# A change to a kernel

A Trainium2 kernel in raw Bass. Each change is traced through the code before it is run; then its result is given, and at the end why.

## The inputs

From the reference program:

~~~python
kernel_name = 'mk_decoder_preln_d2_seqx_r8_6a805e'
~~~

The reference program's inputs, by name, type and shape:

~~~text
x: float32 [16, 128, 256]
ctx_2048: float32 [16, 128, 256]
mask_BxSx4224_bf0: bool [16, 128, 528]
L0_attn_wq: float32 [2048, 256]
L0_attn_bq: float32 [2048]
L0_attn_wk: float32 [2048, 256]
L0_attn_bk: float32 [2048]
L0_attn_wv: float32 [2048, 256]
L0_attn_bv: float32 [2048]
L0_attn_wo: float32 [256, 2048]
L0_attn_bo: float32 [256]
L0_attn_ln_g: float32 [256]
L0_attn_ln_b: float32 [256]
L0_xattn_Wh: float32 [2, 128, 128]
L0_xattn_wg_w: float32 [256, 256]
L0_xattn_wo_w: float32 [256, 256]
L0_xattn_gn_gamma: float32 [256]
L0_xattn_gn_beta: float32 [256]
L0_ffn_ln_gamma: float32 [256]
L0_ffn_ln_beta: float32 [256]
L0_ffn_spline_bases: float32 [64, 4, 16]
L0_ffn_spline_slopes: float32 [64, 4, 16]
L0_ffn_output_scale: float32 [64]
L1_attn_w_qkv: float32 [768, 256]
L1_attn_w_out: float32 [256, 256]
L1_xattn_wq: float32 [256, 256]
L1_xattn_wk: float32 [256, 256]
L1_xattn_wv: float32 [256, 256]
L1_xattn_wo: float32 [256, 256]
L1_ffn_sw1: float32 [128, 256]
L1_ffn_swg: float32 [128, 256]
L1_ffn_sw2: float32 [256, 128]
L1_ffn_rw1: float32 [16, 128, 64]
L1_ffn_rwg: float32 [16, 128, 64]
L1_ffn_rw2: float32 [16, 64, 128]
L1_ffn_Wg: float32 [16, 256]
L1_ffn_Wdown: float32 [64, 256]
L1_ffn_Wup: float32 [256, 64]
L1_ffn_biases: float32 [16]
~~~

## The kernel

This version passes the check below. Parts that the changes do not touch are left out, as marked.

~~~python
import numpy as np
import concourse.bass as bass
from concourse import mybir
from concourse.alu_op_type import AluOpType as ALU
from contextlib import ExitStack
F32 = mybir.dt.float32
F32R = mybir.dt.float32r
BF16 = mybir.dt.bfloat16
ACT = mybir.ActivationFunctionType
AX = mybir.AxisListType
B, S, D = 16, 128, 256
KD = D // 128
# ... lines 13 to 17 left out
def wait(eng, sem, value):
    if isinstance(value, int) and value <= 0:
        return
    eng.wait_ge(sem, value)
def matmul3(nc, out, lhs, rhs, first, last):
    (lh, ll), (rh, rl) = lhs, rhs
    nc.tensor.matmul(out, lh, rl, start=first, stop=False)
    nc.tensor.matmul(out, ll, rh, start=False, stop=False)
    return nc.tensor.matmul(out, lh, rh, start=False, stop=last)
# ... lines 27 to 60 left out
        banks = ctx.enter_context(nc.psum_tensor("banks", [128, 8, 512], F32))
        bank = [banks[:, i, :] for i in range(8)]
# ... lines 63 to 87 left out
    for ins in (lambda: nc.vector.tensor_tensor(square, rstd, rstd, ALU.mult),
                lambda: nc.vector.tensor_tensor(square, square, tmp[:, 4, :], ALU.mult),
                lambda: nc.vector.tensor_scalar(var_eps, square, 1.0 / D, float(eps), ALU.mult, ALU.add)):
# ... lines 91 to 100 left out
def phase_attn0(nc, a, sem, sb_, bank, X, ident, mean, var_eps, rstd, minus_half, stats, ln_tmp, xT_even, ret_in, out_bias, ret_loaded, WV, ctx, ret_V):
    local = ExitStack()
    with local:
# ... lines 104 to 122 left out
        ident_b = sb("ident_b", [128, 128], BF16)
# ... lines 124 to 151 left out
        rstd_ready = sem("rstd_ready")
# ... lines 153 to 166 left out
        exps_done = sem("exps_done")
# ... lines 168 to 181 left out
        QK, V_, SC, PO, OUT, XB = bank[0:2], bank[2], bank[3], bank[4], bank[5:7], bank[7]
# ... lines 183 to 219 left out
        with nc.Block() as block:
# ... lines 221 to 282 left out
            def _(act):
# ... lines 284 to 301 left out
                def round_xT(g):
                    act.wait_ge(xT_evacuated, GROUP * g + GROUP)
                    if g == 1:
                        act.wait_ge(weights_split, len(ITEMS))
                    wait(act, projected[1], HEADS0 * (g - 1))
                    wait(act, v_projected, HEADS0 * (g - 1))
                    nc.scalar.activation(xT_of[g % 2][:, 0], xT_full[:], ACT.Copy).then_inc(xT_rounded, KD)
# ... lines 309 to 360 left out
            def _(dve):
# ... lines 362 to 374 left out
                def normalise(b):
                    dve.wait_ge(rstd_ready, 1 if b < GROUP else 3)
                    if b >= GROUP:
                        dve.wait_ge(x_transposed, b)
                    dst = V[:, 1, b, 0:D] if b < GROUP else xn[:]
                    nc.vector.tensor_scalar(dst, batch(X, b), one(mean, b), one(rstd12, b), ALU.subtract, ALU.mult).then_inc(xn_ready, 1)
# ... lines 381 to 386 left out
                def split_xT(g):
                    for k in (range(KD) if g == 0 else (slice(0, KD),)):
                        dve.wait_ge(xT_rounded, k + 1 if g == 0 else KD * g + KD)
                        nc.vector.tensor_tensor(xT_of[g % 2][:, 1, k], xT_full[:, k], xT_of[g % 2][:, 0, k].bitcast(F32), ALU.subtract).then_inc(xT_split, 1 if g == 0 else KD)
# ... lines 391 to 411 left out
                def step(s, r, g):
# ... lines 413 to 434 left out
                    if live(u, STEPS):
                        dve.wait_ge(exps_done, u + 1)
# ... lines 437 to 465 left out
                nc.vector.tensor_copy(ident_b[:], ident[:]).then_inc(consts_made, 1)
# ... lines 467 to 469 left out
            def _(pe):
# ... lines 471 to 478 left out
                def project_v(s, r, g, quad, i):
# ... lines 480 to 486 left out
                    for k in range(KD):
                        ins = matmul3(nc, V_[:], (xT_hi[:, k, i * S:(i + 1) * S], xT_lo[:, k, i * S:(i + 1) * S]), (WH[2][:, k, cols], WL[2][:, k, cols]),
                                      first=(k == 0), last=(k == KD - 1))
                    ins.then_inc(v_projected, 1)
                def project(s, r, g):
# ... lines 492 to 495 left out
                    for w in range(2):
# ... lines 497 to 499 left out
                        for k in range(KD):
                            ins = matmul3(nc, QK[w][:], (WH[w][:, k, cols], WL[w][:, k, cols]), (xT_hi[:, k, :], xT_lo[:, k, :]),
                                          first=(k == 0), last=(k == KD - 1))
# ... lines 503 to 520 left out
                def score(u, p):
                    for w in range(2):
                        pe.wait_ge(roped_sum[w], u + 1)
                    wait(pe, exps_done, u)
# ... lines 525 to 593 left out
def phase_retention(nc, a, sem, sb_, bank, X, ident, mean, var_eps, rstd, minus_half, stats, ln_tmp, banks, ret_in, out_bias, ret_loaded, ahead, ahead_loaded, kept, free_attn0, V):
    local = ExitStack()
    with local:
        def sb(name, shape, dt=F32):
            return sb_(name, shape, dt, local)
        H_, GROUP, NG, PAIRS = 2, 4, B // 4, B // 2
# ... lines 600 to 638 left out
        stat = sem("ret_stat")
        rstd_ready = sem("ret_rstd_ready")
# ... lines 641 to 662 left out
        with nc.Block() as block:
# ... lines 664 to 670 left out
            def _(pool):
                pool.wait_ge(stat, GROUP + 7)
                nc.gpsimd.tensor_tensor(rstd[:, LAST], var_eps[:, LAST], minus_half[:, LAST], ALU.pow).then_inc(rstd_ready, 1)
# ... lines 674 to 680 left out
            def _(act):
                def round_w(i):
                    nc.scalar.activation(flat(w_hi[:, i]), flat(w_in[:, i]), ACT.Copy).then_inc(w_rounded, 1)
                def round_xT(g):
                    act.wait_ge(x_transposed, g + 1)
                    wait(act, gate_made, 2 * (g - 1))
                    if g == 0:
                        nc.scalar.activation(xT_hi[:, 0, 0], XB[:, 0], ACT.Copy).then_inc(first_hi_ready, 1)
                        nc.scalar.activation(xT_hi[:, 0, 1], XB[:, 1], ACT.Copy).then_inc(xT_hi_ready, 1)
                    else:
                        nc.scalar.activation(xT_hi[:, g % 2], XB, ACT.Copy).then_inc(xT_hi_ready, 1)
# ... lines 692 to 695 left out
                def take_O(p):
                    act.wait_ge(mixed, p + 1)
                    nc.scalar.activation(flat(pair(O, p)), MIX[p % 4], ACT.Copy).then_inc(O_ready, 1)
# ... lines 699 to 704 left out
                nc.scalar.activation(flat(G_hi[:]), VB[:, 0:256], ACT.Copy).then_inc(G_rounded, 1)
# ... lines 706 to 714 left out
                def take_out(p):
                    act.wait_ge(wo_done, p + 1)
                    nc.scalar.activation(flat(pair(X, p)), WOB[p % 2], ACT.Copy).then_inc(added, 1)
# ... lines 718 to 723 left out
            def _(dve):
                TT_, TS, STT = nc.vector.tensor_tensor, nc.vector.tensor_scalar, nc.vector.scalar_tensor_tensor
                def normalise(g):
                    wait(dve, x_transposed, g)
                    if g * GROUP >= EARLY:
                        dve.wait_ge(rstd_ready, 1)
                    for i in range(GROUP):
                        b = GROUP * g + i
                        TS(xn[:, i, :], X[:, b, :], mean[:, b:b + 1], rstd[:, b:b + 1], ALU.subtract, ALU.mult).then_inc(xn_ready, 1)
# ... lines 733 to 736 left out
                def add_out_bias():
# ... lines 738 to 742 left out
                    for b in range(EARLY, B):
                        nc.vector.bn_stats(stats[:, b, :], X[:, b, :]).then_inc(stat, 1)
                def split_xT(g):
                    if g == 0:
                        dve.wait_ge(first_hi_ready, 1)
                        TT_(xT_lo[:, 0, 0], XB[:, 0], xT_hi[:, 0, 0].bitcast(F32), ALU.subtract).then_inc(first_lo_ready, 1)
                        dve.wait_ge(xT_hi_ready, 1)
                        TT_(xT_lo[:, 0, 1], XB[:, 1], xT_hi[:, 0, 1].bitcast(F32), ALU.subtract).then_inc(xT_lo_ready, 1)
                    else:
                        dve.wait_ge(xT_hi_ready, g + 1)
                        TT_(xT_lo[:, g % 2], XB, xT_hi[:, g % 2].bitcast(F32), ALU.subtract).then_inc(xT_lo_ready, 1)
                def split_w(i):
                    dve.wait_ge(w_rounded, i + 1)
                    TT_(flat(w_lo[:, i]), flat(w_in[:, i]), flat(w_hi[:, i]).bitcast(F32), ALU.subtract).then_inc(w_split, 1)
# ... lines 757 to 788 left out
                TT_(flat(G_lo[:]), VB[:, 0:256], flat(G_hi[:]).bitcast(F32), ALU.subtract).then_inc(G_split, 1)
# ... lines 790 to 794 left out
                for g in range(NG):
# ... lines 796 to 802 left out
                    if g == NG - 1:
                        dve.wait_ge(scored, NG)
                        TT_(flat(AT[:]), SB[:, 0:256], decay, ALU.mult).then_inc(AT_ready, 1)
                        dve.wait_ge(AT_ready, 1)
                        STT(flat(AT[:]), flat(AT[:]), -1.0, flat(AT[:]), ALU.mult, ALU.max).then_inc(AT_ready, 1)
                        dve.wait_ge(AT_ready, 2)
                        TS(flat(AT[:]), flat(AT[:]), 1.0, None, ALU.max).then_inc(AT_ready, 1)
                    take_gate(2 * g + 1)
                    if g == 0:
                        dve.wait_ge(stat, GROUP)
                        n = finish_stats(nc, dve, stat, GROUP, stats[:, LAST, :], mean[:, LAST], var_eps[:, LAST], ln_tmp[:, :, LAST], LN_EPS)
                        split_w(1)
                        dve.wait_ge(stat, n)
# ... lines 816 to 836 left out
            def _(pe):
# ... lines 838 to 852 left out
                def project_gate(p):
# ... lines 854 to 857 left out
                    for b in (2 * p, 2 * p + 1):
                        g, toks = b // GROUP, slice(b % GROUP * S, (b % GROUP + 1) * S)
                        for k in range(KD):
                            ins = matmul3(nc, GATE[p % 2][:, b % 2 * D:(b % 2 + 1) * D], (xT_hi[:, g % 2, k, toks], xT_lo[:, g % 2, k, toks]),
                                          (w_hi[:, 0, k, :], w_lo[:, 0, k, :]), first=(k == 0), last=(k == KD - 1))
# ... lines 863 to 884 left out
                def project_out(p):
                    wait(pe, added, p - 1)
                    nc.tensor.matmul(WOB[p % 2], ident[:], flat(pair(X, p)), start=True, stop=False)
                    pe.wait_ge(wyT_lo_ready, p + 1)
                    for j in range(2):
                        for k in range(KD):
                            at = slice((2 * k + j) * 128, (2 * k + j + 1) * 128)
                            ins = matmul3(nc, WOB[p % 2][:, j * D:(j + 1) * D], (xT_hi[:, p % 2, 0, at], xT_lo[:, p % 2, 0, at]), (w_hi[:, 1, k, :], w_lo[:, 1, k, :]),
                                          first=False, last=(k == KD - 1 and j == 1))
# ... lines 894 to 923 left out
def flat(ap):
    return ap.rearrange("p h n -> p (h n)")
# ... lines 926 to 941 left out
def phase_spline(nc, a, sem, sb_, bank, X, ident, mean, var_eps, rstd, minus_half, stats, ln_tmp, banks, w, kept, ahead_loaded, n_ahead):
    local = ExitStack()
    with local:
# ... lines 945 to 963 left out
        part = sb("sp_part", [128, 128], BF16)
# ... lines 965 to 985 left out
        stat = sem("sp_stat")
        rstd12_ready = sem("sp_rstd12_ready")
        rstd_ready = sem("sp_rstd_ready")
# ... lines 989 to 1029 left out
        with nc.Block() as block:
            @block.gpsimd
            def _(pool):
                pool.wait_ge(stat, 8)
                nc.gpsimd.tensor_tensor(rstd12[:, LATE], var12[:, LATE], minus_half[:, LATE], ALU.pow).then_inc(rstd12_ready, 1)
                nc.gpsimd.tensor_tensor(rstd[:, LATE], var_eps[:, LATE], minus_half[:, LATE], ALU.pow).then_inc(rstd_ready, 1)
# ... lines 1036 to 1038 left out
            def _(act):
# ... lines 1040 to 1044 left out
                def round_vo():
                    act.wait_ge(vo_projected, 1)
                    nc.scalar.activation(flat(kept["cr_vo_hi"][:]), bank[0], ACT.Copy).then_inc(vo_rounded, 1)
# ... lines 1048 to 1053 left out
                def take_hot(g):
                    act.wait_ge(hot_transposed, g + 1)
                    nc.scalar.activation(flat(hotT[:, GROUP * g:GROUP * (g + 1), :]), bank[g][0:NT, :], ACT.Copy).then_inc(hotT_ready, 1)
                def take_hot_b(g):
                    act.wait_ge(hotT_ready, g + 1)
                    nc.scalar.activation(flat(hotT_b[:, GROUP * g:GROUP * (g + 1), :]), flat(hotT[:, GROUP * g:GROUP * (g + 1), :]), ACT.Copy).then_inc(hotT_b_ready, 1)
                def make_off(i):
                    nc.scalar.activation(off[:, half(i), :], hot[:, half(i), :], ACT.Identity, bias=big[:], scale=-BIG).then_inc(off_ready, 1)
                def take_found(p):
                    act.wait_ge(looked_up, p + 1)
                    nc.scalar.activation(flat(found[:, 2 * p:2 * p + 2, :]), bank[4 + 2 * (p // 4) + p % 2][:, 0:2 * TABW], ACT.Copy).then_inc(found_ready, 1)
# ... lines 1065 to 1094 left out
                for p in range(B // 2):
                    act.wait_ge(ctx_projected, p + 1)
                    nc.scalar.activation(flat(kept["ctx_out"][:, 2 * p:2 * p + 2, :]), bank[CTX_BANKS[p]], ACT.Copy).then_inc(ctx_out_ready, 1)
            @block.vector
            def _(dve):
# ... lines 1100 to 1105 left out
                def normalise(g):
                    for b in range(GROUP * g, GROUP * (g + 1)):
                        TS(XN[:, b, :], X[:, b, :], mean[:, b:b + 1], rstd12[:, b:b + 1], ALU.subtract, ALU.mult).then_inc(xn_ready, 1)
                dve.wait_ge(ahead_loaded, n_ahead)
                reduce(slope_sum[:], slopes_in[:], AX.X, ALU.add).then_inc(slopes_summed, 1)
                normalise(0)
                nc.vector.memset(part[:], 1.0 / 128).then_inc(consts_made, 1)
# ... lines 1113 to 1116 left out
                normalise(1)
                n = finish_stats(nc, dve, stat, 0, stats[:, LATE, :], mean[:, LATE], var_eps[:, LATE], ln_tmp[:, :, LATE], LN_EPS)
                TS(var12[:, LATE], ln_tmp[:, 4, LATE], (1.0 + LN_EPS) / D, LN_EPS * LN_EPS, ALU.mult, ALU.add).then_inc(stat, 1)
                normalise(2)
                dve.wait_ge(rstd12_ready, 1)
                dve.wait_ge(stat, n)
                normalise(3)
# ... lines 1124 to 1148 left out
                dve.wait_ge(rstd_ready, 1)
# ... lines 1150 to 1155 left out
                TT(flat(kept["cr_vo_lo"][:]), bank[0], flat(kept["cr_vo_hi"][:]).bitcast(F32), ALU.subtract).then_inc(vo_split, 1)
# ... lines 1157 to 1211 left out
            def _(pe):
# ... lines 1213 to 1223 left out
                def score_tiles(g):
                    pe.wait_ge(signs_ready, KD * (g + 1))
                    for i in range(GROUP):
                        dst = bank[4 + g][:, i * NS:(i + 1) * NS]
                        nc.tensor.matmul(dst, part[:], rank[:], start=True, stop=False)
# ... lines 1229 to 1288 left out
def phase_window(nc, a, sem, sb_, bank, X, ident, mean, var_eps, rstd, minus_half, stats, ln_tmp, banks, w, kept, ahead_loaded, n_ahead):
    local = ExitStack()
    with local:
        def sb(name, shape, dt=F32):
            return sb_(name, shape, dt, local)
        NH, DH = 16, 16
        PAIRS, TICKS = B // 2, 2 * B
        CROSS = 2
        cr_xT_hi, cr_xT_lo, cr_qT, cr_kT, cr_V = kept["front"]["cr_xT_hi"], kept["front"]["cr_xT_lo"], kept["cr_qT"], kept["cr_kT"], kept["cr_V"]
        DONE, HALF = 2, B // 2
        scale = 1.0 / DH ** 0.5
        qk_hi, qk_lo, w_hi, w_lo = kept["win_qk_hi"], kept["win_qk_lo"], kept["win_w_hi"], kept["win_w_lo"]
        band_f, parity = w["win_band_in"], w["win_parity"]
        band = sb("win_band", [128, 4, 128], BF16)
        ident_b = sb("win_ident_b", [128, 128], BF16)
# ... lines 1304 to 1312 left out
        P = kept["front"]["win_P"]
        PT = sb("win_PT", [128, 2, 4, 128])
        oT_hi = sb("win_oT_hi", [128, 2, 2, 128], F32R)
        oT_lo = sb("win_oT_lo", [128, 2, 2, 128], F32R)
# ... lines 1317 to 1322 stand in the diff
        V_cleared = sem("win_V_cleared")
        scattered = sem("win_scattered")
        stat = sem("win_stat")
        next_stat = sem("win_next_stat")
        next_rstd = sem("win_next_rstd")
        rstd_ready = sem("win_rstd_ready")
# ... lines 1329 to 1336 left out
        q_lo_ready = sem("win_q_lo_ready")
        k_hi_ready = sem("win_k_hi_ready")
        k_lo_ready = sem("win_k_lo_ready")
        V_ready = sem("win_V_ready")
        scored = sem("win_scored")
        max_found = sem("win_max_found")
        exps_done = sem("win_exps_done")
# ... lines 1344 to 1356 left out
        PREP, SC, PTB, OT = bank[0:2], bank[2:6], bank[6], bank[7]
        wide = lambda ap: ap.rearrange("p k b n -> p (k b n)")
        halves = lambda ap: ap.rearrange("p (a n) -> p a n", a=2)
        with nc.Block() as block:
            @block.gpsimd
# ... lines 1362 to 1378 stand in the diff
                        pool.wait_ge(next_stat, HALF + 7)
                        power(slice(0, HALF)).then_inc(next_rstd, 1)
                    if 8 <= h < 16:
                        which, k = h // 2 % 2, h % 2
# ... lines 1383 to 1389 left out
            def _(act):
                def round_xT(i):
                    act.wait_ge(x_transposed, i + 1)
                    if i < PAIRS:
                        wait(act, v_projected, i)
                    dst = xT_hi[:] if i < PAIRS else cr_xT_hi[:, i - PAIRS]
                    nc.scalar.activation(wide(dst), PREP[i % 2], ACT.Copy).then_inc(xT_hi_ready, 1)
                def round_q(i):
                    act.wait_ge(q_projected, i + 1)
                    if i >= PAIRS:
                        nc.scalar.activation(wide(cr_qT[:, i - PAIRS]), PREP[(i + 1) % 2], ACT.Copy, scale=1.0 / D ** 0.5).then_inc(cross_q_ready, 1)
                        return
                    wait(act, scored, 4 * (i - 1))
                    nc.scalar.activation(wide(q_hi[:, i % 2]), PREP[(i + 1) % 2], ACT.Copy, scale=scale).then_inc(q_hi_ready, 1)
                def round_k(i):
                    act.wait_ge(k_projected, i + 1)
                    if i >= PAIRS:
                        nc.scalar.activation(wide(cr_kT[:, i - PAIRS]), PREP[i % 2], ACT.Copy).then_inc(cross_k_ready, 1)
                        return
                    wait(act, scored, 4 * (i - 1))
                    for par in range(2):
                        nc.scalar.activation(k_hi[:, i % 2, :, :, par, :].rearrange("p k b n -> p (k b) n"),
                                             PREP[i % 2].rearrange("p (k n) -> p k n", n=128), ACT.Copy,
                                             scale=parity[:, par:par + 1]).then_inc(k_hi_ready, 1)
                def take_v(i):
                    act.wait_ge(v_projected, i + 1)
                    if i >= PAIRS:
# ... lines 1417 to 1424 stand in the diff
                def exps(h, s):
                    act.wait_ge(max_found, h + 1)
                    wait(act, p_transposed, 2 * (h - 2) + s + 1)
                    for i in range(4):
                        at = 4 * s + i
                        ins = nc.scalar.activation(P[:, h % 2, s, i, :], SC[2 * (h % 2) + s][:, i * 128:(i + 1) * 128], ACT.Exp,
                                                   bias=neg_max[:, h % 2, at:at + 1], accum_out=exp_sum[:, h % 2, at:at + 1])
                    ins.then_inc(exps_done, 1)
                def round_oT(i):
                    act.wait_ge(weighed, 8 * i + 8)
                    wait(act, out_projected, i)
                    nc.scalar.activation(oT_hi[:].rearrange("p c b n -> p b c n"), OT.rearrange("p (b c n) -> p b c n", b=2, c=2), ACT.Copy).then_inc(oT_hi_ready, 1)
                round_xT(0)
                nc.scalar.activation(band[:], band_f[:].rearrange("p (a n) -> p a n", a=1).broadcast_to([128, 4, 128]), ACT.Copy).then_inc(consts_made, 1)
# ... lines 1439 to 1453 stand in the diff
                    if p == 2 and m >= 1:
                        round_oT(m - 1)
                    if h < TICKS:
                        exps(h, 0)
            @block.vector
            def _(dve):
                def finish_batch(b):
                    scatter(nc, dve, scattered, 2 * (b - DONE) + 1, X, kept["sp_hot"], kept["sp_delta"], spread[:, b % 2:b % 2 + 1, :], slice(b, b + 1)).then_inc(scattered, 1)
                    dve.wait_ge(scattered, 2 * (b - DONE) + 2)
                    nc.vector.bn_stats(stats[:, b, :], X[:, b, :]).then_inc(stat, 1)
# ... lines 1464 to 1466 left out
                def finish_part(part):
                    finish_norms(PARTS[part], stat_done[part] - 7, stat)
                def normalise(i):
                    if i < PAIRS:
                        wait(dve, rstd_ready, (0, 1, 2, 2, 3, 3, 4, 4)[i])
                    else:
                        dve.wait_ge(next_rstd, 1)
                    wait(dve, x_transposed, i)
                    for j in range(2):
                        b = 2 * (i % PAIRS) + j
                        nc.vector.tensor_scalar(xn[:, j, :], X[:, b, :], mean[:, b:b + 1], rstd[:, b:b + 1], ALU.subtract, ALU.mult).then_inc(xn_ready, 1)
                def split_xT(i):
                    dve.wait_ge(xT_hi_ready, i + 1)
                    hi, lo = (xT_hi[:], xT_lo[:]) if i < PAIRS else (cr_xT_hi[:, i - PAIRS], cr_xT_lo[:, i - PAIRS])
                    nc.vector.tensor_tensor(wide(lo), PREP[i % 2], wide(hi).bitcast(F32), ALU.subtract).then_inc(xT_lo_ready, 1)
                def split_q(i):
                    dve.wait_ge(q_hi_ready, i + 1)
# ... lines 1484 to 1491 stand in the diff
                                                       ALU.mult, ALU.subtract).then_inc(k_lo_ready, 1)
                def find_max(h):
                    dve.wait_ge(scored, h + 1)
                    at = 2 + 2 * (h % 2)
                    nc.vector.tensor_reduce(neg_max[:, h % 2, :], banks[:, at:at + 2, :].rearrange("p a (h n) -> p (a h) n", n=128), AX.X, ALU.max,
                                            negate=True).then_inc(max_found, 1)
                def invert(h, s):
                    dve.wait_ge(exps_done, 2 * h + s + 1)
                    nc.vector.reciprocal(inv[:, h % 2, 4 * s:4 * s + 4], exp_sum[:, h % 2, 4 * s:4 * s + 4]).then_inc(inv_ready, 1)
                def take_PT(h, s):
                    dve.wait_ge(p_transposed, 2 * h + s + 1)
                    wait(dve, weighed, 2 * (h - 1) + s + 1)
                    nc.vector.tensor_copy(flat(PT[:, s]), PTB).then_inc(PT_ready, 1)
                def split_oT(i):
                    dve.wait_ge(oT_hi_ready, i + 1)
                    nc.vector.tensor_tensor(oT_lo[:].rearrange("p c b n -> p b c n"), OT.rearrange("p (b c n) -> p b c n", b=2, c=2),
                                            oT_hi[:].rearrange("p c b n -> p b c n").bitcast(F32), ALU.subtract).then_inc(oT_lo_ready, 1)
                def add_out(i):
                    dve.wait_ge(out_projected, i + 1)
                    rows = X[:, 2 * i:2 * i + 2, :].rearrange("p b n -> p (b n)")
                    nc.vector.tensor_tensor(rows, PREP[i % 2], rows, ALU.add).then_inc(added, 1)
                def restat(i):
                    dve.wait_ge(added, i + 1)
                    for b in (2 * i, 2 * i + 1):
                        nc.vector.bn_stats(stats[:, b, :], X[:, b, :]).then_inc(next_stat, 1)
                normalise(0)
                finish_batch(2)
# ... lines 1519 to 1540 stand in the diff
                        invert(h - 1, 1)
                    if p == 2:
                        if m + 1 < PAIRS:
                            split_q(m + 1)
                        if 0 <= m - 1 < PAIRS:
                            split_oT(m - 1)
                    if p == 3 and m + 1 < PAIRS:
                        split_k(m + 1)
                    if p == 0 and 0 <= m - 2 < PAIRS:
# ... lines 1550 to 1571 stand in the diff
                            ins = nc.tensor.transpose(PREP[i % 2][:, at:at + 128], xn[:, j, k * 128:(k + 1) * 128], ident[:])
                    ins.then_inc(x_transposed, 1)
                def project_qk(i, which):
                    dst = PREP[(i + 1 - which) % 2]
                    for c in range(KD):
                        cols = slice(which * D + c * 128, which * D + (c + 1) * 128)
                        for k in range(KD):
                            if i < PAIRS:
                                weight, x = (qk_hi[:, k, cols], qk_lo[:, k, cols]), (xT_hi[:, k], xT_lo[:, k])
                            else:
                                part = slice(c * 128, (c + 1) * 128)
                                weight, x = (kept["cr_qk_hi"][:, which, k, part], kept["cr_qk_lo"][:, which, k, part]), (cr_xT_hi[:, i - PAIRS, k], cr_xT_lo[:, i - PAIRS, k])
                            ins = matmul3(nc, dst[:, c * D:(c + 1) * D], weight, tuple(part.rearrange("p b n -> p (b n)") for part in x),
                                          first=(k == 0), last=(k == KD - 1))
# ... lines 1586 to 1590 left out
                    if i == PAIRS:
                        pe.wait_ge(cross_split, 4)
                    project_qk(i, 0).then_inc(q_projected, 1)
                def project_k(i):
# ... lines 1595 to 1603 stand in the diff
                            if i < PAIRS:
# ... lines 1605 to 1611 stand in the diff
                    wait(pe, k_lo_ready, min(2 * i + 6, 2 * PAIRS))
                    wait(pe, cross_k_ready, i + 3 - PAIRS)
                    for j in range(2):
                        for k in range(KD):
                            ins = matmul3(nc, PREP[i % 2][:, j * D:(j + 1) * D], (oT_hi[:, k, j], oT_lo[:, k, j]), (w_hi[:, 1, k, :], w_lo[:, 1, k, :]),
                                          first=(k == 0), last=(k == KD - 1))
# ... lines 1618 to 1629 stand in the diff
                                rows = slice(32 * (2 * hf + s), 32 * (2 * hf + s) + 32)
                                ins = nc.tensor.matmul(SC[2 * (h % 2) + s][:, k * 256:(k + 1) * 256], lhs[rows, i % 2, k, j, :],
                                                       rhs[rows, i % 2, k, j].rearrange("p a n -> p (a n)"), start=False, stop=True, skip_group_check=True)
                    ins.then_inc(scored, 1)
# ... lines 1634 to 1639 left out
                def weigh(h, s):
                    i, j, hf = h // 4, h // 2 % 2, h % 2
                    pe.wait_ge(PT_ready, 2 * h + s + 1)
                    if s == 0 and h % 4 == 0:
                        pe.wait_ge(V_ready, i + 1)
                        wait(pe, oT_lo_ready, i)
                    at = (2 * j + hf) * 128
                    for c in range(4):
                        head = 8 * (c // 2) + 2 * (2 * hf + s) + c % 2
                        ins = nc.tensor.matmul(OT[32 * c:32 * c + 32, at:at + 128], V[:, i % 2, j, head, :], PT[:, s, c, :],
                                               start=(s == 0), stop=(s == 1), skip_group_check=True)
                    ins.then_inc(weighed, 1)
                def keep_busy(count):
                    for _ in range(count):
                        nc.tensor.matmul(OT, qk_hi[:, 0, 0:128], qk_hi[:, 0, :], start=True, stop=True)
# ... lines 1655 to 1662 stand in the diff
                    m, p = h // 4, h % 4
                    if h < TICKS:
                        score(h)
                    if 0 <= h - 3 < TICKS:
# ... lines 1667 to 1672 left out
                    if m + 1 < PAIRS + CROSS:
                        (transpose_x, project_q, project_k, project_v)[p](m + 1)
                    if 0 <= h - 2 < TICKS:
                        transpose_p(h - 2, 1)
def phase_cross(nc, a, sem, sb_, bank, X, ident, mean, var_eps, rstd, minus_half, stats, ln_tmp, kept, w):
    local = ExitStack()
    with local:
        def sb(name, shape, dt=F32):
            return sb_(name, shape, dt, local)
        PAIRS, FIRST, AHEAD = B // 2, 8, 12
# ... lines 1683 to 1695 left out
        rstd_ready = sem("cr_rstd_ready")
# ... lines 1697 to 1705 left out
        V_ready = sem("cr_V_ready")
        scored = sem("cr_scored")
        max_found = sem("cr_max_found")
        exps_done = sem("cr_exps_done")
# ... lines 1710 to 1724 left out
        XB, QB, KB, VB, SC, PB, OUT = bank[0], bank[1], bank[2], bank[3], bank[4:6], bank[6], bank[7]
        FRONT_BANKS = bank[0:2], bank[2:4]
        wide = lambda ap: ap.rearrange("p k b n -> p (k b n)")
        with nc.Block() as block:
            @block.gpsimd
            def _(pool):
                for tile in ("moe_wg_hi", "moe_wg_lo"):
                    nc.gpsimd.memset(front[tile][:].bitcast(F32), 0.0).then_inc(front_set, 1)
                for some, done, count, ready in ((slice(FIRST, B), ln, 7, rstd_ready), (slice(0, AHEAD), next_stat, AHEAD + 7, next_rstd)):
# ... lines 1734 to 1736 left out
            def _(act):
                def round_xT(i):
                    act.wait_ge(x_transposed, i + 1 - CAME)
                    wait(act, v_projected, 2 * (i - 1 - CAME))
                    nc.scalar.activation(wide(xT_hi[:, i % 2]), XB, ACT.Copy).then_inc(xT_hi_ready, 1)
# ... lines 1742 to 1749 left out
                def take_v(b):
                    act.wait_ge(v_projected, b + 1 - 2 * CAME)
                    wait(act, weighed, b - 3)
                    nc.scalar.activation(V[:, b // 2 % 2, b % 2, :], VB[:, b % 2 * D:(b % 2 + 1) * D], ACT.Copy).then_inc(V_ready, 1)
                def exponentiate(b):
                    act.wait_ge(max_found, b + 1)
                    wait(act, p_transposed, b - 1)
                    nc.scalar.activation(flat(P[:, b % 2]), SC[b % 2][:, 0:2 * 128], ACT.Exp, bias=neg_max[:, b % 2:b % 2 + 1], accum_out=exp_sum[:, b:b + 1]).then_inc(exps_done, 1)
                def take_PT(b):
                    act.wait_ge(p_transposed, b + 1)
                    wait(act, weighed, b - 1)
                    nc.scalar.activation(flat(PT[:, b % 2]), PB[:, 0:2 * 128], ACT.Copy).then_inc(PT_ready, 1)
# ... lines 1762 to 1774 left out
                for i in range(PAIRS):
# ... lines 1776 to 1785 left out
                    if i + 2 < PAIRS:
                        round_xT(i + 2)
# ... lines 1788 to 1796 left out
            def _(dve):
                def finish_norms(some, done, count):
                    return finish_stats(nc, dve, done, count, stats[:, some, :], mean[:, some], var_eps[:, some], ln_tmp[:, :, some], LN_EPS)
                def normalise(i):
                    if 2 * i >= FIRST:
                        dve.wait_ge(rstd_ready, 1)
                        dve.wait_ge(ln, 7)
                    wait(dve, x_transposed, i - CAME)
                    for j in range(2):
                        b = 2 * i + j
                        nc.vector.tensor_scalar(xn[:, j, :], X[:, b, :], mean[:, b:b + 1], rstd[:, b:b + 1], ALU.subtract, ALU.mult).then_inc(xn_ready, 1)
                def split_xT(i):
                    dve.wait_ge(xT_hi_ready, i + 1 - CAME)
                    nc.vector.tensor_tensor(wide(xT_lo[:, i % 2]), XB, wide(xT_hi[:, i % 2]).bitcast(F32), ALU.subtract).then_inc(xT_lo_ready, 1)
                def find_max(b):
                    dve.wait_ge(scored, b + 1)
                    nc.vector.tensor_reduce(neg_max[:, b % 2:b % 2 + 1], SC[b % 2][:, 0:2 * 128], AX.X, ALU.max, negate=True).then_inc(max_found, 1)
                def invert(b):
                    dve.wait_ge(exps_done, b + 1)
# ... lines 1816 to 1835 left out
                normalise(CAME)
                finish_norms(slice(FIRST, B), ln, 0)
                for i in range(PAIRS):
                    find_max(2 * i)
                    find_max(2 * i + 1)
                    if CAME < i + 2 < PAIRS:
                        normalise(i + 2)
# ... lines 1843 to 1853 left out
                    if i + 2 < PAIRS:
                        split_xT(i + 2)
# ... lines 1856 to 1863 left out
            def _(pe):
# ... lines 1865 to 1872 left out
                def project_qk(i, which, dst):
                    pe.wait_ge(xT_lo_ready, i + 1 - CAME)
                    for c in range(KD):
                        cols = slice(c * 128, (c + 1) * 128)
                        for k in range(KD):
                            ins = matmul3(nc, dst[:, c * D:(c + 1) * D], (qk_hi[:, which, k, cols], qk_lo[:, which, k, cols]),
                                          (xT_hi[:, i % 2, k].rearrange("p b n -> p (b n)"), xT_lo[:, i % 2, k].rearrange("p b n -> p (b n)")),
                                          first=(k == 0), last=(k == KD - 1))
# ... lines 1881 to 1884 left out
                def project_k(i):
                    wait(pe, kT_ready, i - CAME)
                    project_qk(i, 1, KB).then_inc(k_projected, 1)
                def project_v(b):
                    i, j = b // 2, b % 2
                    wait(pe, V_ready, b - 2 * CAME)
                    for k in range(KD):
                        ins = matmul3(nc, VB[:, j * D:(j + 1) * D], (xT_hi[:, i % 2, k, j], xT_lo[:, i % 2, k, j]), (vo_hi[:, k, :], vo_lo[:, k, :]),
                                      first=(k == 0), last=(k == KD - 1))
                    ins.then_inc(v_projected, 1)
                def score(b):
# ... lines 1896 to 1899 left out
                    wait(pe, exps_done, b - 1)
                    for c in range(KD):
                        for at, keys in ((0, ctx[:, c, b * S:(b + 1) * S]), (128, kT[:, i % 2, c, j])):
                            ins = nc.tensor.matmul(SC[b % 2][:, at:at + 128], qT[:, i % 2, c, j], keys, start=(c == 0 and at == 0), stop=(c == KD - 1),
                                                   skip_group_check=True)
                    ins.then_inc(scored, 1)
                def transpose_p(b):
                    pe.wait_ge(exps_done, b + 1)
# ... lines 1908 to 1911 left out
                def weigh(b):
                    pe.wait_ge(PT_ready, b + 1)
                    wait(pe, V_ready, b + 1 - 2 * CAME)
# ... lines 1915 to 1918 left out
                def transpose_front(g, half):
                    if half == 0:
# ... lines 1921 to 1923 left out
                        else:
                            pe.wait_ge(V_ready, B - 2 * CAME)
# ... lines 1926 to 1931 left out
                for i in range(PAIRS - 1):
# ... lines 1933 to 1939 left out
                    if i > 0:
                        project_k(i + 1)
# ... lines 1942 to 1960 left out
def phase_moe(nc, a, sem, sb_, bank, X, ident, mean, var_eps, rstd, minus_half, stats, ln_tmp, w, out, spare, front):
    local = ExitStack()
    with local:
# ... lines 1964 to 1996 left out
        rstd_ready = sem("moe_rstd_ready")
# ... lines 1998 to 2041 left out
        with nc.Block() as block:
# ... lines 2043 to 2073 left out
            def _(pool):
                pool.wait_ge(ln, 7)
                nc.gpsimd.tensor_tensor(rstd[:, EARLY:], var_eps[:, EARLY:], minus_half[:, EARLY:], ALU.pow).then_inc(rstd_ready, 1)
# ... lines 2077 to 2084 left out
            def _(act):
                def normalise(g):
                    if GROUP * g >= EARLY:
                        act.wait_ge(neg_mean_ready, 1)
                    for i in range(2):
                        b = GROUP * g + i
                        nc.scalar.activation(xn[:, g % 2, i, :], X[:, b, :], ACT.Identity, bias=neg_mean[:, b:b + 1], scale=rstd[:, b:b + 1]).then_inc(xn_act, 1)
# ... lines 2092 to 2111 left out
                normalise(2)
                round_XT(1)
                normalise(3)
# ... lines 2115 to 2141 left out
            def _(dve):
# ... lines 2143 to 2149 left out
                def normalise(g):
                    for i in range(2, GROUP):
                        b = GROUP * g + i
                        TS(xn[:, g % 2, i, :], X[:, b, :], mean[:, b:b + 1], rstd[:, b:b + 1], ALU.subtract, ALU.mult).then_inc(xn_dve, 1)
# ... lines 2154 to 2161 left out
                dve.wait_ge(rstd_ready, 1)
# ... lines 2163 to 2234 left out
            def _(pe):
# ... lines 2236 to 2244 left out
                def route(g):
                    wait(pe, XT_split, KD * g)
                    cols = slice((3 - g) * EW, (7 - g) * EW)
                    for k in range(KD):
                        ins = matmul3(nc, LOGITS, (wg_hi[:, k, cols], wg_lo[:, k, cols]), (XT_hi[:, k, g, :], XT_lo[:, k, g, :]),
                                      first=(g == 0 and k == 0), last=(g == NG - 1 and k == KD - 1))
                    ins.then_inc(logits_done, 1)
                def project(dst, i, g):
                    for k in range(KD):
                        ins = matmul3(nc, dst, (w_hi[:, i, k, :], w_lo[:, i, k, :]), (XT_hi[:, k, g, :], XT_lo[:, k, g, :]),
                                      first=(k == 0), last=(k == KD - 1))
# ... lines 2256 to 2421 left out
    for name, src in (("wqT", "L0_attn_wq"), ("wkT", "L0_attn_wk"), ("wvT", "L0_attn_wv"), ("woT", "L0_attn_wo")):
        arrays[name] = np.ascontiguousarray(np.asarray(inputs[src]).T)
    for name, src in (("ln_gT", "L0_attn_ln_g"), ("ln_bT", "L0_attn_ln_b"), ("bvT", "L0_attn_bv"),
                      ("bqT", "L0_attn_bq"), ("bkT", "L0_attn_bk")):
        arrays[name] = np.ascontiguousarray(np.asarray(inputs[src]).reshape(-1, 128).T)
    for name, src in (("ffn_gammaT", "L0_ffn_ln_gamma"), ("ffn_betaT", "L0_ffn_ln_beta")):
# ... lines 2428 to 2434 left out
    for name, src in (("x_wqT", "L1_xattn_wq"), ("x_wkT", "L1_xattn_wk"), ("x_woT", "L1_xattn_wo"),
                      ("WgT", "L1_ffn_Wg"), ("WdownT", "L1_ffn_Wdown"), ("sw1T", "L1_ffn_sw1"), ("swgT", "L1_ffn_swg"),
                      ("sw2T", "L1_ffn_sw2"), ("WupT", "L1_ffn_Wup")):
        arrays[name] = np.ascontiguousarray(np.asarray(inputs[src]).T)
    for name, src in (("rw1T", "L1_ffn_rw1"), ("rwgT", "L1_ffn_rwg"), ("rw2T", "L1_ffn_rw2")):
# ... lines 2440 to 2447 left out
    arrays.update(cosT_k=cosT, sinT_k=sinT, cosT_q=cosT * scale, sinT_q=sinT * scale)
# ... lines 2449 to 2471 left out
~~~

## The check

Each version is built for the chip and then run in the instruction-level simulator with its race detector on. The run must end, and the outputs must be finite and agree with the reference within bounds. A version can fail by a data race, a semaphore race, a deadlock, NaN or inf, wrong values, a read of memory that it has not written, or a refusal by the build. The simulator fills memory that was never written with NaN and refuses most reads of bytes that still belong to an earlier tile.

## Change 1, to the kernel above

~~~diff
--- before.py
+++ after.py
@@ -1317,6 +1317,8 @@
         neg_max = sb("win_neg_max", [128, 2, 8])
         exp_sum = sb("win_exp_sum", [128, 2, 8])
         inv = sb("win_inv", [128, 2, 8])
+        FINISHED = 5, 6, 7, None, 8, 9, 10, 11, None, 12, None, 13, None, 14, None, 15
+        PART_AT = {2: 1, 8: 2, 16: 3}
         PARTS = slice(2, 4), slice(4, 8), slice(8, 12), slice(12, 16)
         stat_done = [some.stop - DONE + 7 * (part + 1) for part, some in enumerate(PARTS)]
         consts_made = sem("win_consts_made")
@@ -1362,17 +1364,16 @@
             def _(pool):
                 def power(some):
                     return nc.gpsimd.tensor_tensor(rstd[:, some], var_eps[:, some], minus_half[:, some], ALU.pow)
-                for part in range(2):
-                    pool.wait_ge(stat, stat_done[part])
-                    power(PARTS[part]).then_inc(rstd_ready, 1)
+                pool.wait_ge(stat, stat_done[0])
+                power(PARTS[0]).then_inc(rstd_ready, 1)
                 for h in range(TICKS):
                     for s in range(2):
                         pool.wait_ge(inv_ready, 2 * h + s + 1)
                         some = P[:, h % 2, s]
                         nc.gpsimd.tensor_tensor(some, some, inv[:, h % 2, 4 * s:4 * s + 4].rearrange("p (h n) -> p h n", n=1).broadcast_to([128, 4, 128]),
                                                 ALU.mult).then_inc(probs_ready, 1)
-                    if h in (7, 15):
-                        part = 2 + h // 8
+                    if h in (1, 7, 15):
+                        part = 1 + (h + 1) // 8
                         pool.wait_ge(stat, stat_done[part])
                         power(PARTS[part]).then_inc(rstd_ready, 1)
                     if h == 4 * 5 + 2:
@@ -1417,8 +1418,9 @@
                         nc.scalar.activation(cr_V[:, i - PAIRS].rearrange("p i d -> p (i d)"), PREP[(i + 1) % 2], ACT.Copy).then_inc(V_ready, 1)
                         return
                     wait(act, weighed, 8 * (i - 1))
+                    values = PREP[(i + 1) % 2] if i > 0 else OT
                     for ql in range(2):
-                        src = PREP[(i + 1) % 2].rearrange("p (h l a d) -> p h l a d", l=2, a=2, d=DH)[:, :, ql]
+                        src = values.rearrange("p (h l a d) -> p h l a d", l=2, a=2, d=DH)[:, :, ql]
                         dst = V[:, i % 2].rearrange("p b (h l a) d -> p (b h) l a d", l=2, a=2)[:, :, ql, :, DH * ql:DH * ql + DH]
                         ins = nc.scalar.activation(dst, src, ACT.Copy)
                     ins.then_inc(V_ready, 1)
@@ -1439,15 +1441,16 @@
                 nc.scalar.activation(ident_b[:], ident[:], ACT.Copy).then_inc(consts_made, 1)
                 nc.scalar.activation(V[:].rearrange("p a b h d -> p (a b h d)").rearrange("p (a n) -> p a n", n=128),
                                      ident[:].rearrange("p (a n) -> p a n", a=1).broadcast_to([128, 16, 128]), ACT.Copy, scale=0.0).then_inc(V_cleared, 1)
+                round_k(0)
                 round_q(0)
-                round_k(0)
                 act.wait_ge(V_cleared, 1)
                 take_v(0)
+                round_xT(1)
                 for h in range(TICKS + 5):
                     m, p = h // 4, h % 4
                     if p == 0 and 0 < m < PAIRS + CROSS:
                         take_v(m)
-                    if p > 0 and m + 1 < PAIRS + CROSS:
+                    if p > 0 and m + 1 < PAIRS + CROSS and h != 1:
                         (round_xT, round_q, round_k)[p - 1](m + 1)
                     if 0 <= h - 1 < TICKS:
                         exps(h - 1, 1)
@@ -1484,8 +1487,8 @@
                     nc.vector.scalar_tensor_tensor(wide(q_lo[:, i % 2]), PREP[(i + 1) % 2], scale, wide(q_hi[:, i % 2]).bitcast(F32),
                                                    ALU.mult, ALU.subtract).then_inc(q_lo_ready, 1)
                 def split_k(i):
-                    dve.wait_ge(k_hi_ready, 2 * i + 2)
                     for par in range(2):
+                        dve.wait_ge(k_hi_ready, 2 * i + par + 1)
                         nc.vector.scalar_tensor_tensor(k_lo[:, i % 2, :, :, par, :].rearrange("p k b n -> p (k b) n"),
                                                        PREP[i % 2].rearrange("p (k n) -> p k n", n=128), parity[:, par:par + 1],
                                                        k_hi[:, i % 2, :, :, par, :].rearrange("p k b n -> p (k b) n").bitcast(F32),
@@ -1519,22 +1522,22 @@
                 split_xT(0)
                 finish_batch(3)
                 finish_part(0)
+                split_k(0)
+                split_q(0)
+                normalise(1)
                 finish_batch(4)
-                normalise(1)
-                finish_batch(5)
-                split_q(0)
-                finish_batch(6)
-                split_k(0)
                 for h in range(TICKS + 7):
                     m, p = h // 4, h % 4
                     if 0 <= h - 1 < TICKS:
                         invert(h - 1, 0)
                     if 0 <= h - 3 < TICKS:
                         take_PT(h - 3, 1)
-                    if p == 1 and m + 1 < PAIRS + CROSS:
+                    if p == 1 and 0 < m < PAIRS + CROSS - 1:
                         split_xT(m + 1)
                     if h < TICKS:
                         find_max(h)
+                    if h == 0:
+                        split_xT(1)
                     if 0 <= h - 2 < TICKS:
                         take_PT(h - 2, 0)
                     if 0 <= h - 1 < TICKS:
@@ -1550,22 +1553,22 @@
                         add_out(m - 2)
                     if p == 1 and 0 <= m - 2 < PAIRS:
                         restat(m - 2)
-                    if p == 2 and m + 2 < PAIRS + CROSS:
+                    if p == (2 if m > 0 else 3) and m + 2 < PAIRS + CROSS:
                         normalise(m + 2)
-                    if h == 0:
-                        finish_batch(7)
-                        finish_part(1)
-                    if h % 2 == 1 and h < 16:
-                        finish_batch(8 + h // 2)
-                    if h in (8, 16):
-                        finish_part(1 + h // 8)
+                    if h < len(FINISHED) and FINISHED[h]:
+                        finish_batch(FINISHED[h])
+                    if h in PART_AT:
+                        finish_part(PART_AT[h])
                     if p == 1 and m == 5:
                         finish_norms(slice(0, HALF), HALF, next_stat)
             @block.tensor
             def _(pe):
                 def transpose_x(i):
                     pe.wait_ge(xn_ready, 2 * i + 2)
-                    wait(pe, V_ready, i)
+                    if i == 1:
+                        pe.wait_ge(q_lo_ready, 1)
+                    else:
+                        wait(pe, V_ready, i)
                     for k in range(KD):
                         for j in range(2):
                             at = (2 * k + j) * 128
@@ -1595,9 +1598,9 @@
                     pe.wait_ge(xT_lo_ready, i + 1)
                     project_qk(i, 1).then_inc(k_projected, 1)
                 def project_v(i):
-                    if i < PAIRS:
+                    if 0 < i < PAIRS:
                         pe.wait_ge(q_lo_ready, i + 1)
-                    else:
+                    elif i >= PAIRS:
                         pe.wait_ge(cross_q_ready, i - PAIRS + 1)
                     for j in range(2):
                         for k in range(KD):
@@ -1605,7 +1608,7 @@
                                 x, weight = (xT_hi[:, k, j], xT_lo[:, k, j]), (w_hi[:, 0, k, :], w_lo[:, 0, k, :])
                             else:
                                 x, weight = (cr_xT_hi[:, i - PAIRS, k, j], cr_xT_lo[:, i - PAIRS, k, j]), (kept["cr_vo_hi"][:, k, :], kept["cr_vo_lo"][:, k, :])
-                            ins = matmul3(nc, PREP[(i + 1) % 2][:, j * D:(j + 1) * D], x, weight, first=(k == 0), last=(k == KD - 1))
+                            ins = matmul3(nc, (PREP[(i + 1) % 2] if i > 0 else OT)[:, j * D:(j + 1) * D], x, weight, first=(k == 0), last=(k == KD - 1))
                     ins.then_inc(v_projected, 1)
                 def project_out(i):
                     pe.wait_ge(oT_lo_ready, i + 1)
@@ -1618,12 +1621,12 @@
                     ins.then_inc(out_projected, 1)
                 def score(h):
                     i, j, hf = h // 4, h // 2 % 2, h % 2
+                    wait(pe, exps_done, 2 * (h - 1))
+                    for s in range(2):
+                        nc.tensor.matmul(SC[2 * (h % 2) + s], ident_b[:], flat(band[:]), start=True, stop=True)
                     if h % 4 == 0:
                         pe.wait_ge(q_lo_ready, i + 1)
                         pe.wait_ge(k_lo_ready, 2 * i + 2)
-                    wait(pe, exps_done, 2 * (h - 1))
-                    for s in range(2):
-                        nc.tensor.matmul(SC[2 * (h % 2) + s], ident_b[:], flat(band[:]), start=True, stop=True)
                     for k in range(KD):
                         for lhs, rhs in ((q_hi, k_lo), (q_lo, k_hi), (q_hi, k_hi)):
                             for s in range(2):
@@ -1655,8 +1658,8 @@
                 keep_busy(2)
                 transpose_x(0)
                 keep_busy(4)
+                project_k(0)
                 project_q(0)
-                project_k(0)
                 project_v(0)
                 pe.wait_ge(consts_made, 2)
                 for h in range(TICKS + 5):
~~~

### Trace

1. Hunks in order.
- Tables `FINISHED` (16 entries) and `PART_AT` are added.
- Pool: part 0's power stays in the prologue. Parts 1, 2, 3 follow h = 1, 7, 15, on `stat` and `rstd_ready`.
- `take_v(0)` reads OT (bank 7) instead of PREP[1].
- ACT prologue: `round_k(0)` precedes `round_q(0)`. `round_xT(1)` moves out of h = 1.
- `split_k` waits per half on `k_hi_ready`.
- DVE: `split_k(0)`, `split_q(0)`, `normalise(1)` and the `finish_batch` calls are reordered. `split_xT(1)` moves to h = 0 and `normalise(2)` to h = 3.
- PE: `transpose_x(1)` waits `q_lo_ready` instead of `V_ready`. `project_v(0)` drops its wait and writes OT. In `score` the band matmuls precede the q/k waits. `project_k(0)` precedes `project_q(0)`.

2. Statistics counts. `stat_done` is 4-2+7 = 9, 8-2+14 = 20, 12-2+21 = 31, 16-2+28 = 42. `finish_batch` needs b in order, since it waits `2 * (b - DONE) + 2`. The order is 2, 3, 4 in the prologue, then h0:5, h1:6, h2:7, h4:8, h5:9, h6:10, h7:11, h9:12, h11:13, h13:14, h15:15, which is sequential. `PART_AT` calls part 1 at h=2 after six batches (6+7 = 13 = stat_done[1]-7), part 2 at h=8 after ten, and part 3 at h=16 after fourteen. All agree.

3. Can Pool block DVE? `part = 1 + (h + 1) // 8` gives 1, 2, 3 at h = 1, 7, 15. After h=1 Pool waits `stat` 20, reached at the end of DVE's h=2. Before that DVE needs `take_PT(0, 0)` (h=0 probabilities, already made) and `invert(1, 1)` (no Pool work of h=2). At h=3, `normalise(2)` waits `rstd_ready` 2, which Pool raises from `stat` 20 alone. `take_PT(0, 1)` and `take_PT(1, 0)` need Pool trips 0 and 1, both done before its wait. At h=7, Pool waits for DVE's h=8, which takes PT of (5,1) and (6,0) only. `normalise(4)` at h=10 needs 3 and `normalise(6)` at h=18 needs 4. No cycle appears.

4. Prologue banks. x(0) is in PREP[0], k(0) in PREP[0], q(0) in PREP[(0+1)%2] = PREP[1], v(0) in OT. `project_k` waits `xT_lo_ready` 1, so ACT and DVE have finished with x(0). q(0) and v(0) follow on PE and inherit that wait. ACT takes k then q, and DVE splits k then q, matching PE's order.

5. Does OT collide? `keep_busy` writes OT earlier on the same PE queue, where matmuls complete in order. `project_v(0)` uses `first=(k == 0)` for each column half. The second start clears bits only after the first half is complete. `take_v(0)` waits `v_projected` 1. The first `weigh(0, 0)` waits `V_ready` 1, after the last OT read. Its own `start=(s == 0)` clears the v bits and replaces the v data in the columns it writes. Both AP rearrangements see a 512-column bank, so the shapes hold. Some loop lines of PE are left out; no printed line writes OT in between.

6. `transpose_x(1)` writes PREP[1] before `take_v(0)` need be done. PREP[1] held only q(0), whose last reader is `split_q(0)`, and `pe.wait_ge(q_lo_ready, 1)` covers it and the ACT read that preceded it. `xn_ready` 4 comes from `normalise(1)`, itself after `x_transposed` 1. `transpose_x(2)` to PREP[0] still waits `V_ready` 2, after v(1) is taken.

7. `round_xT(1)` overwrites the single xT_hi. It waits `v_projected` 1, and v(0) is PE's last use of x(0). `split_xT(1)` overwrites xT_lo after `xT_hi_ready` 2, which implies the same. Does ACT in the prologue block the loop? It needs `transpose_x(1)`, behind `score(0)`, which needs only q_lo 1, k_lo 2 and consts. DVE's `find_max(0)` needs `scored` 1, then `split_xT(1)`. ACT then runs `exps(0, 0)`. No cycle. At h=1 ACT skips x(1); on DVE `0 < m < 9` skips it too, so each counter rises once per pair. At m=1 both handle x(2), and at m=8 both handle x(9).

8. Pair 1: `project_q(1)` writes PREP[0], whose k(0) was released by `score(0)` waiting `k_lo_ready` 2. `project_k(1)` writes PREP[1] after `xT_lo_ready` 2. `project_v(1)` writes PREP[0] after `q_lo_ready` 2. `normalise(2)` waits `x_transposed` 2, so xn is free.

9. Band matmuls before the q/k waits: `consts_made` 2 is waited on before the loop, and `exps_done` 2(h-1) still stands above them. For h=4 that means 6, so tick 2's reads of the same two banks are over. The q/k products follow with start=False on bits that the band set. Only the order changed.

10. `split_k`: values first. Each ACT half adds one, so for i=0 the waits are 1 and 2, for i=1 3 and 4, for i=7 15 and 16. Half 0 reads `k_hi[..., 0, :]`, complete at the first count; ACT then writes the other `par` index, disjoint bytes. There is no stale read.

11. The bank itself: after half 0, ACT's second activation reads PREP[i%2] while DVE's first `scalar_tensor_tensor` reads the same PREP[i%2]. The old wait 2i+2 prevented that. The Trainium skill's PSUM page says ScalarE and VectorE reads of one bank and quadrant collide on silicon, reads against reads included. So the overlap is real and repeats for every pair. Does it break the check? Neither access writes PSUM, so no ordering of data is lost and the values computed are the same. Whether the detector reports two readers is not shown by any printed line. This stays open as the sole fault found.

12. Later PREP[i%2] writers wait for `k_lo_ready` in `score` at 2i+2 and in `project_out`. The second split waits for ACT's second half, so k_lo 2i+2 implies both readers ended.

13. Same-engine reads: `normalise(1)` reads X of batches 2 and 3 and their mean after `rstd_ready` 1, which follows `stat` 9. `normalise(2)` reads batches 4 and 5 after `stat` 20. Moving `finish_batch(4)` behind it touches other rows.

14. Weighing: counts, slots, OT reuse and the early transpose all close. The riskiest new access to data is v(0) in OT, closed by `pe.wait_ge(V_ready, i + 1)` in `weigh`. What remains is the pair of concurrent ACT and DVE reads of one PREP bank, a chip hazard that becomes a B only if the detector counts reads against reads. A pass is the likelier forecast, with B as the alternative.

Verdict before the run: it passes the check (chance of passing: 64 in 100).

### Result

The version failed with a data race.

~~~text
PsumBankConflict: PSUM bank conflict (core 0): DVE READ(banks) and the earlier Activation READ(banks) both use PSUM bank 0, partitions 0-31, and nothing orders them: the earlier instruction is Activation instruction #873 and engine DVE is only synchronized with Activation instructions through #872.
Prior Instruction I-8303 : ACT Activation out=[dt.float32r@win_k_hi_set+128:[[2048, 128], [256, 4], [1, 128]]] in=[dt.float32@banks_set:[[4096, 128], [1, 512]], 0, dt.float32@win_parity_set+1:[[2, 128], [1, 1]], 0] func=ActivationFunctionType.Copy  update:S[win_k_hi_ready]++1
Current Instruction I-8852 : DVE TensorScalarPtr wait:S[win_k_hi_ready]>=1 out=[dt.float32r@win_k_lo_set:[[2048, 128], [256, 4], [1, 128]]] in=[dt.float32@banks_set:[[4096, 128], [1, 512]], dt.float32@win_parity_set:[[2, 128], [1, 1]], dt.float32@win_k_hi_set:[[2048, 128], [256, 4], [1, 128]]] op0=AluOpType.mult reverse0=False op1=AluOpType.subtract reverse1=False apply_transpose=False is_tensor_scalar_addr=False is_scalar_tensor_tensor=True is_tensor_tensor_scan=False negate_second_output=False  update:S[win_k_lo_ready]++1
~~~

## Trying a fix

Step 11 found this overlap and left it open. Activation #873 is the second half of `round_k(0)`, reading bank 0; the DVE instruction waits only for `win_k_hi_ready` 1, which #872 raises. The detector does count reads against reads, so `split_k` has to wait for 2i+2 before either half.

~~~diff
--- before.py
+++ after.py
@@ -1488,6 +1488,6 @@
                                                    ALU.mult, ALU.subtract).then_inc(q_lo_ready, 1)
                 def split_k(i):
+                    dve.wait_ge(k_hi_ready, 2 * i + 2)
                     for par in range(2):
-                        dve.wait_ge(k_hi_ready, 2 * i + par + 1)
                         nc.vector.scalar_tensor_tensor(k_lo[:, i % 2, :, :, par, :].rearrange("p k b n -> p (k b) n"),
                                                        PREP[i % 2].rearrange("p (k n) -> p k n", n=128), parity[:, par:par + 1],
~~~

With the wait at 2i+2 back above the loop, both ACT reads of PREP[i % 2] end before the first DVE read, in every pair. ACT raises both counts in `round_k` without waiting between them, so no cycle can arise. The reordered prologue, v(0) in OT and the early x(1) stay. The remaining risk is a second conflict that the first one hid, in OT or PREP[1]; the trace's counts for these hold, so a pass is likely. Chance of passing: 85 in 100.

The patched version passed the check.

The run confirms that with the wait for 2i+2 above the loop the reported conflict is gone and no second one shows; the patched version was not run on a chip. The patch cures the fault. It takes back the whole `split_k` hunk, and with it the overlap of VectorE's first half with ScalarE's second. The other hunks passed together, so none is proven alone. No other printed place needs mending.

## Why change 1 failed

The deciding rule stands on the Trainium skill's PSUM page: two different engines must not be in one bank and quadrant together, two reads included. Before the change, the one wait for `2 * i + 2` kept both ScalarE reads ahead of either VectorE read.

The fault is not only the detector's: on a chip, overlapping reads here would be a bank collision. The page reports `PSUM_COLLISION`, status 1004, and mostly wrong data in colliding readers. This kernel was not run on a chip.

The trace in hindsight. Step 11 found the exact pair and the old wait that had kept it apart, and it cited the rule that ScalarE and VectorE reads collide. It then set the finding aside: "Neither access writes PSUM, so no ordering of data is lost and the values computed are the same." It is true that neither access writes PSUM, but it does not follow on a chip that the values are the same, since the same page says colliding readers mostly get wrong data.

It left open whether the detector reports two readers; the run shows that it does. With two activations, one increment each, and a first wait of 1, the missing order could be read from the printed code before the run.

Step 10 is right about the `k_hi` bytes but looks only at the destination. Step 14 then gave a pass as likelier over a hazard already established. The counts in steps 2 and 3 (9, 20, 31, 42, and the power trips at 1, 7, 15) recount correctly, and the patched version passed with them unchanged.

To carry over. When a wait on several ScalarE instructions is split so VectorE can start after the first, check the source PSUM bank as well as the destination bytes: two reads of one bank and quadrant by different engines need an order.
